# A change to a kernel

A Trainium2 kernel in raw Bass. Each change is traced through the code before it is run; then its result is given, and at the end why.

## The inputs

From the reference program:

~~~python
kernel_name = 'mk_macaron_d1_jaxref_r8_fdc018'
_drawn_inputs = setup_inputs
def setup_inputs(seed: int=0):
    np.random.seed(seed)
    _w = jnp.asarray
    def _L0_attn_setup():
        import jax, jax.numpy as jnp
        import numpy as np
        D_MODEL = 256
        N_HEADS = 16
        HEAD_DIM = D_MODEL // N_HEADS
        key = jax.random.key(seed)
        ks = jax.random.split(key, 5)
        b, l, d = (2, 256, D_MODEL)
        x = jax.random.normal(ks[0], (b, l, d), dtype=jnp.float32)
        s_qkv = 1.0 / np.sqrt(d)
        W_qkv = jax.random.uniform(ks[1], (3 * d, d), dtype=jnp.float32, minval=-s_qkv, maxval=s_qkv)
        b_qkv = jax.random.uniform(ks[2], (3 * d,), dtype=jnp.float32, minval=-s_qkv, maxval=s_qkv)
        W_out = jax.random.uniform(ks[3], (d, d), dtype=jnp.float32, minval=-s_qkv, maxval=s_qkv)
        b_out = jax.random.uniform(ks[4], (d,), dtype=jnp.float32, minval=-s_qkv, maxval=s_qkv)
        return {'x': x, 'W_qkv': W_qkv, 'b_qkv': b_qkv, 'W_out': W_out, 'b_out': b_out}
    _L0_attn_in = _L0_attn_setup()
    def _L0_ffn_setup():
        import jax, jax.numpy as jnp
        import numpy as np
        HIDDEN = 256
        N_EXPERTS = 8
        N_SHARED = 2
        TOP_K = 2
        MOE_FF = 176
        SHARED_FF = N_SHARED * MOE_FF
        SCALE = 2.5
        BATCH, SEQ = (2, 128)
        key = jax.random.key(seed)
        ks = jax.random.split(key, 8)
        s = 0.02
        return {'hidden_states': jax.random.normal(ks[0], (BATCH, SEQ, HIDDEN), jnp.float32), 'gate_w': jax.random.normal(ks[1], (N_EXPERTS, HIDDEN), jnp.float32) * s, 'shared_wg': jax.random.normal(ks[2], (SHARED_FF, HIDDEN), jnp.float32) * s, 'shared_wu': jax.random.normal(ks[3], (SHARED_FF, HIDDEN), jnp.float32) * s, 'shared_wd': jax.random.normal(ks[4], (HIDDEN, SHARED_FF), jnp.float32) * s, 'exp_wg': jax.random.normal(ks[5], (N_EXPERTS, MOE_FF, HIDDEN), jnp.float32) * s, 'exp_wu': jax.random.normal(ks[6], (N_EXPERTS, MOE_FF, HIDDEN), jnp.float32) * s, 'exp_wd': jax.random.normal(ks[7], (N_EXPERTS, HIDDEN, MOE_FF), jnp.float32) * s}
    _L0_ffn_in = _L0_ffn_setup()
    _d = {'L0_attn_x': _L0_attn_in['x'], 'L0_attn_W_qkv': _L0_attn_in['W_qkv'], 'L0_attn_b_qkv': _L0_attn_in['b_qkv'], 'L0_attn_W_out': _L0_attn_in['W_out'], 'L0_attn_b_out': _L0_attn_in['b_out'], 'L0_ffn_gate_w': _L0_ffn_in['gate_w'], 'L0_ffn_shared_wg': _L0_ffn_in['shared_wg'], 'L0_ffn_shared_wu': _L0_ffn_in['shared_wu'], 'L0_ffn_shared_wd': _L0_ffn_in['shared_wd'], 'L0_ffn_exp_wg': _L0_ffn_in['exp_wg'], 'L0_ffn_exp_wu': _L0_ffn_in['exp_wu'], 'L0_ffn_exp_wd': _L0_ffn_in['exp_wd']}
    _x0 = _d['L0_attn_x']
    _d['L0_attn_x'] = jax.random.normal(jax.random.fold_in(jax.random.key(seed), 1), (4, 1024, 256), dtype=_x0.dtype)
    del _x0
    return _d
def setup_inputs(seed=0):
    import zlib
    import numpy as np
    out = dict(_drawn_inputs(seed))
    spreads = {}
    factors = {'L0_ffn_shared_wg': 2.873,
     'L0_ffn_shared_wu': 2.839,
     'L0_ffn_shared_wd': 2.84,
     'L0_ffn_gate_w': 3.099,
     'L0_ffn_exp_wg': 2.689}
    for name, (base, spread) in spreads.items():
        noise = np.random.default_rng([zlib.crc32(name.encode()), seed]).standard_normal(out[name].shape)
        drawn = base * np.exp(spread * noise) if base else spread * noise
        out[name] = jnp.asarray(drawn.astype(out[name].dtype))
    for name, factor in factors.items():
        out[name] = (out[name] * factor).astype(out[name].dtype)
    return out
~~~

## The kernel

This version passes the check below. Parts that the changes do not touch are left out, as marked.

~~~python
from contextlib import ExitStack
import concourse.bass as bass
from concourse import mybir
ALU = mybir.AluOpType
ACT = mybir.ActivationFunctionType
AX = mybir.AxisListType
F32 = mybir.dt.float32
F32R = mybir.dt.float32r
BF16 = mybir.dt.bfloat16
I32 = mybir.dt.int32
U32 = mybir.dt.uint32
ds = bass.ds
P = 128
TOP_K = 2
PARTS = 3
# ... lines 16 to 26 left out
def since(n, k):
    return not isinstance(n, int) or n >= k
def until(n, k, total):
    return not isinstance(n, int) or n + k < total
def half(n, k):
    return n // 2 if isinstance(n, int) else (n - k % 2) // 2
# ... lines 33 to 37 left out
    def sem(name):
        made.append(nc.alloc_semaphore(f"{tag}_{name}"))
        return made[-1]
    stack.callback(clear)
    return sem
class Shapes:
    def __init__(self, x, w_up, w_down, gate):
# ... lines 45 to 54 left out
        self.HD = 16
        self.HEADS = self.D // self.HD
        self.G = self.HEADS // 4
        assert self.NS == 2 and self.NC == 2 and 2 * self.FH == self.FF and P // 2 < self.FH <= P and self.NT % 4 == 0 and self.NJ % 4 == 0
def feed_forward(nc, tag, S, X, ST, MV, ident, w_up, w_down, w_shared, gate, xn_dram, y_dram, out_dram):
    D, NT, NU, NS, FF, E, NJ, FH = S.D, S.NT, S.NU, S.NS, S.FF, S.E, S.NJ, S.FH
    NG = NT * TOP_K
    with ExitStack() as ctx:
        def sb(name, shape, dt=F32):
            return ctx.enter_context(nc.sbuf_tensor(f"{tag}_{name}", shape, dt))
# ... lines 65 to 77 left out
        NW = NT // 4
        assert NW <= NU <= NW + 2
        with ExitStack() as c1:
            sem = semaphores(nc, c1, f"{tag}1")
            def sb1(name, shape, dt=F32):
                return c1.enter_context(nc.sbuf_tensor(f"{tag}1_{name}", shape, dt))
            def ps1(name, shape):
                return c1.enter_context(nc.psum_tensor(f"{tag}1_{name}", shape, F32))
# ... lines 86 to 177 left out
            def raw_target(u, b):
                return 48 * (half(u, b) + 1) - 16 * b
# ... lines 180 to 183 left out
            def _(sp):
                sp.dma_start(GW[:, :, :], gate.rearrange("(c p) e -> p c e", p=P)).then_inc(gate_in, 16)
                def load_unit(u):
                    b = u % 2
                    if u >= 2:
                        sp.wait_ge(split_w, u - 1)
                    sp.dma_start(stage[:, b, :].rearrange("p (c f) -> p c f", c=2),
                                 w_up[:, u, :].rearrange("(c p) f -> p c f", p=P)).then_inc(raw_in[b], 16)
                    for at, rows, dst in down_parts(u):
                        src = w_shared[at:at + rows, :] if u < NS else w_down[u - NS, at:at + rows, :]
                        sp.dma_start(stageD[0:rows, b, dst, :], src).then_inc(raw_in[b], 16)
# ... lines 195 to 198 left out
                for k in range(2):
                    sp.wait_ge(xn_out[k], 16 * (NW // 2))
            @block.gpsimd
            def _(pool):
# ... lines 203 to 210 left out
                for u in range(NU):
# ... lines 212 to 216 left out
                    nc.gpsimd.tensor_tensor(WUl[:, :, wu], up, WUh[:, :, wu].bitcast(F32), ALU.subtract)
                    for _, rows, slot in down_parts(u):
# ... lines 219 to 224 left out
                        last = nc.gpsimd.tensor_tensor(lo, stageD[0:rows, b, slot, :], hi.bitcast(F32), ALU.subtract)
# ... lines 226 to 236 left out
            def _(act):
                act.wait_ge(rstd_in, 1)
                nc.scalar.activation(RSTD[:, :], RSTD[:, :], ACT.Sqrt).then_inc(rstd_out, 1)
                def x_high(w, k, i):
# ... lines 241 to 243 left out
                    nc.scalar.activation(xh[:, k, :, i * P:(i + 1) * P],
                                         ps_x[i][:, 0:D].rearrange("p (c n) -> p c n", c=2),
                                         ACT.Copy).then_inc(xh_done, 1)
                def weights_high(u, b):
                    act.wait_ge(raw_in[b], raw_target(u, b))
                    nc.scalar.activation(WUh[:, :, ds(u * (2 * FF), 2 * FF)],
                                         stage[:, b, :].rearrange("p (c f) -> p c f", c=2),
                                         ACT.Copy).then_inc(weights_hi, 1)
                    shared = isinstance(u, int) and u < NS
                    for _, rows, slot in down_parts(u if shared else NS):
# ... lines 254 to 257 left out
                        nc.scalar.activation(hi, stageD[0:rows, b, slot, :], ACT.Copy).then_inc(weights_hi, 1)
                for i in range(4):
                    x_high(0, 0, i)
                for w, k in steps(act, NW, 2):
# ... lines 262 to 264 left out
                    if until(w, 1, NW):
# ... lines 266 to 270 left out
                    nc.scalar.activation(LT[:, k, :], ps_lt[k][:, :], ACT.Copy).then_inc(lt_copied, 1)
                    weights_high(w, k)
                act.wait_ge(gate_done, NW)
                nc.scalar.activation(SC[:, :, :].rearrange("p t e -> p (t e)"), ps_gate[:, :],
                                     ACT.Sigmoid).then_inc(sig_done, 1)
                weights_high(NW, NW % 2)
                act.wait_ge(pre_done, 1)
                nc.scalar.activation(PRE[:, :], ps_count[:, 0, :], ACT.Copy).then_inc(pre_copied, 1)
                nc.scalar.activation(TOT[:, :], ps_count[:, 1, :], ACT.Copy).then_inc(pre_copied, 1)
                for u in range(NW + 1, NU):
                    weights_high(u, u % 2)
                act.wait_ge(slot_parts, 1)
                for n in range(8):
# ... lines 284 to 286 left out
                    nc.scalar.activation(TSEL[:, n % 2, :, 0, :], EQT[:, n % 2, :, :], ACT.Copy,
                                         scale=par_f[:, :]).then_inc(par_ids, 1)
            @block.vector
            def _(dve):
# ... lines 291 to 298 left out
                nc.vector.tensor_tensor(ADD[:, :], ident[0:2 * E, 0:E], ident[0:2 * E, E:2 * E], ALU.add)
                link(nc.vector.tensor_copy(GWhl[:, :, 0:E], GW[:, :, :]))
                nc.vector.tensor_tensor(GWhl[:, :, E:2 * E], GW[:, :, :], GWhl[:, :, 0:E].bitcast(F32),
                                        ALU.subtract).then_inc(gate_w, 1)
# ... lines 303 to 305 left out
                nc.vector.tensor_scalar(RSTD[:, :], MV[:, :, 1], EPS, None, ALU.add).then_inc(rstd_in, 1)
                dve.wait_ge(rstd_out, 1)
                link(nc.vector.reciprocal(RSTD[:, :], RSTD[:, :]))
                def normalise(w, k, i):
                    if since(w, 2):
                        dve.wait_ge(xT_done, 4 * w + i - 7)
                        if i == 0:
                            dve.wait_ge(xn_out[k], 16 * half(w, k))
                    t = 4 * w + i
                    nc.vector.tensor_scalar(XN[:, k, i, :], X2[:, ds(t * D, D)], MV2[:, ds(2 * t, 1)],
                                            RSTD[:, ds(t, 1)], ALU.subtract, ALU.mult).then_inc(xn_ready, 1)
                def x_low(w, k, i):
                    dve.wait_ge(xh_done, 4 * w + i + 1)
                    nc.vector.tensor_tensor(xl[:, k, :, i * P:(i + 1) * P],
                                            ps_x[i][:, 0:D].rearrange("p (c n) -> p c n", c=2),
                                            xh[:, k, :, i * P:(i + 1) * P].bitcast(F32),
                                            ALU.subtract).then_inc(xl_done, 1)
                for i in range(4):
                    normalise(0, 0, i)
                for w, k in steps(dve, NW, 2):
                    for i in range(4):
                        if until(w, 1, NW):
# ... lines 328 to 339 left out
                for k in range(TOP_K):
# ... lines 341 to 348 left out
                    if k == 0:
                        link(nc.vector.scalar_tensor_tensor(SC2[:, :, :], OH[:, 0, :, :], -4.0, SC[:, :, :],
                                                            ALU.mult, ALU.add))
                        src = SC2
                nc.vector.tensor_tensor(SEL[:, :, :].rearrange("p e t -> p t e"), OH[:, 0, :, :],
                                        OH[:, 1, :, :], ALU.add).then_inc(sel_done, 1)
                link(nc.vector.tensor_tensor(DEN[:, :], M12[:, 0, :], M12[:, 1, :], ALU.add))
                link(nc.vector.tensor_scalar(DEN[:, :], DEN[:, :], 1e-20, None, ALU.add))
# ... lines 357 to 364 left out
                link(nc.vector.tensor_tensor_scan(CUMf, ones_f[:, :], TOT[:, :], 0.0, ALU.mult, ALU.add))
                link(nc.vector.tensor_tensor(EXCf, CUMf, TOT[:, :], ALU.subtract))
                link(nc.vector.tensor_tensor(CNT[:, :], CUM[:, :, NT - 1], EXC[:, :, 0], ALU.subtract))
                link(nc.vector.tensor_scalar(CNTi[:, :], CNT[:, :], float(P - 1), None, ALU.add))
# ... lines 369 to 371 left out
                link(nc.vector.tensor_tensor_scan(CT[:, :], ones_f[:, 0:E], NTI[:, :], 0.0, ALU.mult, ALU.add))
                link(nc.vector.tensor_tensor(BASE[:, :], CT[:, :], NTI[:, :], ALU.subtract))
                link(nc.vector.scalar_tensor_tensor(BASE[:, :], BASE[:, :], float(P), EXC[:, :, 0],
                                                    ALU.mult, ALU.subtract))
                link(nc.vector.tensor_tensor(SLOTf, EXCf, PRE[:, :], ALU.add))
                link(nc.vector.tensor_tensor(SLOT[:, :, :], SLOT[:, :, :],
                                             BASE[:, :].unsqueeze(2).to_broadcast([P, E, NT]), ALU.add))
                for k in range(TOP_K):
                    link(nc.vector.tensor_tensor(EQ[:, :, :], OH[:, k, :, :],
                                                 SLOT[:, :, :].rearrange("p e t -> p t e"), ALU.mult))
                    link(nc.vector.tensor_reduce(SL[:, k, :], EQ[:, :, :], AX.X, ALU.add))
# ... lines 383 to 393 left out
                link(nc.vector.tensor_reduce(UF[:, :], GE[:, :, :], AX.X, ALU.add))
                link(nc.vector.tensor_scalar(unit_i[:, :], UF[:, :], float(E - 1), float(NS), ALU.min, ALU.add))
# ... lines 396 to 409 left out
                link(nc.vector.scalar_tensor_tensor(tok_u[:, :], tokf[:, NJ:2 * NJ], float(P), tokf[:, 0:NJ],
                                                    ALU.mult, ALU.add))
            @block.tensor
            def _(pe):
# ... lines 414 to 437 left out
                for w, k in steps(pe, NW, 2):
                    if until(w, 1, NW):
# ... lines 440 to 444 left out
                turn_logits(NW - 1, 1)
# ... lines 446 to 463 left out
def expert_stage(nc, tag, S, ident, WUh, WUl, WDh, WDl, tok_u, unit_i, xn_dram, y_dram):
    D, FF, NU, NS, NJ, FH = S.D, S.FF, S.NU, S.NS, S.NJ, S.FH
    with ExitStack() as c2:
        def sb(name, shape, dt=F32):
            return c2.enter_context(nc.sbuf_tensor(f"{tag}2_{name}", shape, dt))
        def ps(name):
            return [c2.enter_context(nc.psum_tensor(f"{tag}2_{name}{i}", [P, 512], F32)) for i in range(2)]
        sem = semaphores(nc, c2, f"{tag}2")
# ... lines 472 to 502 left out
        def _(sp):
            for j, k in steps(sp, NJ, 4):
                sp.wait_ge(y_copied, j + 1)
                sp.dma_start(y_dram[ds(j * P, P), :], YS[:, k, :]).then_inc(y_out[k], 16)
            for k in range(4):
                sp.wait_ge(y_out[k], 16 * (NJ // 4))
        @block.scalar
        def _(act):
            def y_copy(j, k):
# ... lines 512 to 514 left out
                nc.scalar.activation(YS[:, k, :], ps_y[k % 2][:, 0:D], ACT.Copy).then_inc(y_copied, 1)
            def x_high(j, k):
# ... lines 517 to 519 left out
                nc.scalar.activation(xs[0][:, k % 2, :], ps_x[k % 2][:, 0:D], ACT.Copy).then_inc(xh_done, 1)
            def h_high(j, k):
# ... lines 522 to 524 left out
                nc.scalar.activation(hs[0][:, k % 2, :], ps_h[k % 2][0:FH, 0:2 * P], ACT.Copy).then_inc(hh_done, 1)
# ... lines 526 to 541 left out
        def _(dve):
            def x_low(j, k):
                dve.wait_ge(xh_done, j + 1)
                nc.vector.tensor_tensor(xs[1][:, k % 2, :], ps_x[k % 2][:, 0:D],
                                        xs[0][:, k % 2, :].bitcast(F32), ALU.subtract).then_inc(xl_done, 1)
            def h_low(j, k):
                dve.wait_ge(hh_done, j + 1)
                nc.vector.tensor_tensor(hs[1][:, k % 2, :], ps_h[k % 2][0:FH, 0:2 * P],
                                        hs[0][:, k % 2, :].bitcast(F32), ALU.subtract).then_inc(hl_done, 1)
# ... lines 551 to 624 left out
def shared_stage(nc, tag, S, X, ST, MV, RSTD, W12, slots_u, ident, WUh, WUl, WSh, WSl, y_dram, out_dram):
# ... lines 626 to 628 left out
    with ExitStack() as c3:
        def sb(name, shape, dt=F32):
            return c3.enter_context(nc.sbuf_tensor(f"{tag}3_{name}", shape, dt))
        def ps(name):
            return [c3.enter_context(nc.psum_tensor(f"{tag}3_{name}{i}", [P, 512], F32)) for i in range(2)]
        sem = semaphores(nc, c3, f"{tag}3")
# ... lines 635 to 675 left out
        def _(sp):
            if out_dram is not None:
                for t, k in steps(sp, NT, 4):
                    sp.wait_ge(x_done, t + 1)
                    sp.dma_start(out_dram[ds(t * P, P), :], X2[:, ds(t * D, D)]).then_inc(stored, 16)
                sp.wait_ge(stored, 16 * NT)
        @block.scalar
        def _(act):
            def x_high(t, k):
# ... lines 685 to 687 left out
                nc.scalar.activation(xs[0][:, k % 2, :], ps_x[k % 2][:, 0:D], ACT.Copy).then_inc(xh_done, 1)
            def h_high(t, k):
# ... lines 690 to 692 left out
                nc.scalar.activation(hs[0][:, k % 2, :], ps_h[k % 2][:, 0:HC * P], ACT.Copy).then_inc(hh_done, 1)
# ... lines 694 to 706 left out
        def _(dve):
            nc.vector.memset(H[:, :, HF:HC * P], 0.0).then_inc(zeroed, 1)
            def normalise(t, k):
                if since(t, 4):
                    dve.wait_ge(xT_done, t - 3)
                nc.vector.tensor_scalar(XN[:, k, :], X2[:, ds(t * D, D)], MV2[:, ds(2 * t, 1)],
                                        RSTD[:, ds(t, 1)], ALU.subtract, ALU.mult).then_inc(xn_ready, 1)
            def x_low(t, k):
                dve.wait_ge(xh_done, t + 1)
                nc.vector.tensor_tensor(xs[1][:, k % 2, :], ps_x[k % 2][:, 0:D],
                                        xs[0][:, k % 2, :].bitcast(F32), ALU.subtract).then_inc(xl_done, 1)
            def h_low(t, k):
                dve.wait_ge(hh_done, t + 1)
                nc.vector.tensor_tensor(hs[1][:, k % 2, :], ps_h[k % 2][:, 0:HC * P],
                                        hs[0][:, k % 2, :].bitcast(F32), ALU.subtract).then_inc(hl_done, 1)
            def add_expert(t, k, c):
# ... lines 723 to 727 left out
                nc.vector.scalar_tensor_tensor(x_t, YG[:, k, c, :], W2[:, ds(t + c * NT, 1)], x_t,
                                               ALU.mult, ALU.add).then_inc(mixed, 1)
            def add_shared(t, k):
# ... lines 731 to 733 left out
                nc.vector.scalar_tensor_tensor(x_t, ps_y[k % 2][:, 0:D], HALF, x_t,
                                               ALU.mult, ALU.add).then_inc(x_done, 1)
# ... lines 736 to 789 left out
                    last = nc.tensor.matmul(ps_u[s][:, 0:2 * FF], xs[a][:, k % 2, c * P:(c + 1) * P],
                                            W_up[b][:, c, s * 2 * FF:(s + 1) * 2 * FF],
                                            start=i == 0, stop=i == len(plan) - 1)
                last.then_inc(up_done, 1)
            def transpose_h(t, k):
                pe.wait_ge(h_ready, 2 * t + 2)
                for c in range(HC):
                    last = nc.tensor.transpose(ps_h[k % 2][:, c * P:(c + 1) * P], H[:, k % 2, c * P:(c + 1) * P],
                                               ident[:, :])
                last.then_inc(hT_done, 1)
            def down(t, k):
                if since(t, 2):
                    pe.wait_ge(x_done, t - 1)
                pe.wait_ge(hl_done, t + 1)
                plan = split_passes(HC)
                for i, (c, a, b) in enumerate(plan):
                    rows = min(P, HF - c * P)
                    last = nc.tensor.matmul(ps_y[k % 2][:, 0:D], hs[a][0:rows, k % 2, c * P:(c + 1) * P],
                                            W_down[b][0:rows, c, :], start=i == 0, stop=i == len(plan) - 1)
                last.then_inc(y_done, 1)
            transpose_x(0, 0)
            pe.wait_ge(zeroed, 1)
            for t, k in steps(pe, NT, 4):
                up(t, k, 0)
                if until(t, 1, NT):
                    transpose_x(t + 1, (k + 1) % 4)
                if since(t, 1):
                    transpose_h(t - 1, (k - 1) % 4)
                up(t, k, 1)
                if since(t, 2):
                    down(t - 2, (k - 2) % 4)
            transpose_h(NT - 1, 3)
            down(NT - 2, 2)
            down(NT - 1, 3)
def attention(nc, S, X, ST, MV, ident, w_qkv, b_qk, b_v, w_out, b_out):
    with ExitStack() as ctx:
        V = ctx.enter_context(nc.sbuf_tensor("V", [P, S.NT, S.HEADS, S.HD + 1], F32))
        qk_dram = nc.dram_tensor("qk_scratch", (S.B, S.G, PARTS, P, S.L), BF16, kind="Internal").ap()
        x_dram = nc.dram_tensor("x_scratch", (S.T, S.D), F32, kind="Internal").ap()
        QO = [ctx.enter_context(nc.sbuf_tensor(f"QO{i}", [P, S.HEADS // S.G, S.L], BF16)) for i in range(4)]
        KO = [ctx.enter_context(nc.sbuf_tensor(f"KO{i}", [P, S.HEADS // S.G, S.L], BF16)) for i in range(4)]
        project_stage(nc, S, X, ST, MV, ident, w_qkv, b_qk, b_v, V, QO, KO, qk_dram, x_dram)
# ... lines 832 to 838 stand in the diff
    operand, src, at = (QO, q, 0) if n % 2 == 0 else (KO, kk, GF)
    eng.dma_start(operand[g % 4][part * HD:(part + 1) * HD, :, :].rearrange("e (h c) l -> e h c l", h=2),
                  qk_dram[g // S.G, g % S.G, src, at:at + GF, :]
                  .rearrange("(h e c) l -> e h c l", h=2, c=2)).then_inc(done, 16)
def project_stage(nc, S, X, ST, MV, ident, w_qkv, b_qk, b_v, V, QO, KO, qk_dram, x_dram):
    D, NT, HD, HEADS, G, L = S.D, S.NT, S.HD, S.HEADS, S.G, S.L
    GF = D // G
    W = 4 * P
    assert G == 4
    NW = S.T // W
    with ExitStack() as c:
        def sb(name, shape, dt=F32):
            return c.enter_context(nc.sbuf_tensor(f"p_{name}", shape, dt))
        def ps(name, n=2):
            return [c.enter_context(nc.psum_tensor(f"p_{name}{i}", [P, 512], F32)) for i in range(n)]
        sem = semaphores(nc, c, "p")
        WR = sb("WR", [P, 2, 3 * D])
        Wh = sb("Wh", [P, 2, 3 * D], F32R)
        Wl = sb("Wl", [P, 2, 3 * D], F32R)
        BQK = sb("BQK", [P, G])
        BV = sb("BV", [P, D])
# ... lines 860 to 866 stand in the diff
        MV2 = MV[:, :, :].rearrange("p t s -> p (t s)")
        V2 = V[:, :, :, :].rearrange("p t h e -> p (t h e)")
        weights_in = sem("weights_in")
        weights_hi = sem("weights_hi")
        weights = sem("weights")
        ones = sem("ones")
        chain = sem("chain")
        rstd_in = sem("rstd_in")
        rstd_out = sem("rstd_out")
        xn_ready = sem("xn_ready")
        xT_done = sem("xT_done")
        xh_done = sem("xh_done")
        xl_done = sem("xl_done")
        qk_done = sem("qk_done")
        part1_done = sem("part1_done")
        rest_done = sem("rest_done")
        part2_done = sem("part2_done")
# ... lines 884 to 889 stand in the diff
        block = c.enter_context(nc.Block())
        @block.sync
        def _(sp):
            sp.dma_start(WR[:, :, :], w_qkv.rearrange("(c p) f -> p c f", p=P)).then_inc(weights_in, 16)
            sp.dma_start(BQK[:, :], b_qk).then_inc(weights_in, 16)
# ... lines 895 to 928 stand in the diff
            act.wait_ge(rstd_in, 1)
            nc.scalar.activation(RSTD[:, :], RSTD[:, :], ACT.Sqrt).then_inc(rstd_out, 1)
            act.wait_ge(weights_in, 48)
            for c in (1, 0):
                nc.scalar.activation(Wh[:, c, :], WR[:, c, :], ACT.Copy).then_inc(weights_hi, 1)
            def x_high(w, k, i):
                act.wait_ge(xT_done, 4 * w + i + 1)
                if i == 0 and since(w, 2):
                    act.wait_ge(v_done, 4 * w - 4)
# ... lines 938 to 946 stand in the diff
                for g in range(G):
# ... lines 948 to 960 stand in the diff
            def link(ins):
                count[0] += 1
                ins.then_inc(chain, 1)
                dve.wait_ge(chain, count[0])
            for t in range(NT):
                last = nc.vector.bn_aggr(MV[:, t, :], ST[:, t, :])
            link(last)
            nc.vector.tensor_scalar(RSTD[:, :], MV[:, :, 1], EPS, None, ALU.add).then_inc(rstd_in, 1)
            dve.wait_ge(rstd_out, 1)
            link(nc.vector.reciprocal(RSTD[:, :], RSTD[:, :]))
            dve.wait_ge(weights_in, 48)
            dve.wait_ge(ones, 1)
            def normalise(w, i):
                if since(w, 1):
                    dve.wait_ge(xT_done, 4 * w + i - 3)
                t = 4 * w + i
                nc.vector.tensor_scalar(XN[:, i, :], X2[:, ds(t * D, D)], MV2[:, ds(2 * t, 1)],
                                        RSTD[:, ds(t, 1)], ALU.subtract, ALU.mult).then_inc(xn_ready, 1)
            def x_low(w, k, i):
                dve.wait_ge(xh_done, 4 * w + i + 1)
                nc.vector.tensor_tensor(xs[1][:, k, :, i * P:(i + 1) * P],
                                        ps_x[i % 2][:, 0:D].rearrange("p (c n) -> p c n", c=2),
                                        xs[0][:, k, :, i * P:(i + 1) * P].bitcast(F32),
                                        ALU.subtract).then_inc(xl_done, 1)
            for i in range(4):
                normalise(0, i)
            dve.wait_ge(weights_hi, 2)
            nc.vector.tensor_tensor(Wl[:, 0, :], WR[:, 0, :], Wh[:, 0, :].bitcast(F32),
                                    ALU.subtract).then_inc(weights, 1)
            for i in range(4):
                x_low(0, 0, i)
            normalise(1, 0)
            for w, k in steps(dve, NW, 2):
                for g in range(G):
                    if g + 1 < G and until(w, 1, NW):
                        normalise(w + 1, g + 1)
                    if g + 1 == G and until(w, 2, NW):
                        normalise(w + 2, 0)
                    if until(w, 1, NW):
                        x_low(w + 1, 1 - k, g)
                    dve.wait_ge(part1_done, G * w + g + 1)
# ... lines 1002 to 1008 stand in the diff
                        V2[:, ds(t * (HEADS * (HD + 1)), HEADS * (HD + 1))]
                        .rearrange("p (h e) -> p h e", h=HEADS)[:, :, 0:HD],
                        ps_v[g % 2][:, 0:D].rearrange("p (h e) -> p h e", h=HEADS),
                        BV[:, :].rearrange("p (h e) -> p h e", h=HEADS), ALU.add).then_inc(v_copied, 1)
        @block.tensor
        def _(pe):
            Ws = (Wh, Wl)
            def transpose_x(w, i):
                pe.wait_ge(xn_ready, 4 * w + i + 1)
                if i >= 2 or since(w, 1):
                    pe.wait_ge(xl_done, 4 * w + i - 1)
                for c in range(2):
                    last = nc.tensor.transpose(ps_x[i % 2][:, c * P:(c + 1) * P],
                                               XN[:, i, c * P:(c + 1) * P], ident[:, :])
                last.then_inc(xT_done, 1)
            for i in range(4):
                transpose_x(0, i)
            pe.wait_ge(weights, 2)
            for w, k in steps(pe, NW, 2):
                pe.wait_ge(xl_done, 4 * w + 4)
                for g in range(G):
                    if until(w, 1, NW):
                        transpose_x(w + 1, g)
                    if g >= 2 or since(w, 1):
                        pe.wait_ge(rest_done, G * w + g - 1)
                    for i, (c, a, b) in enumerate(split_passes(2)):
                        wt = Ws[a][:, c, 2 * g * GF:2 * (g + 1) * GF]
                        last = nc.tensor.matmul(ps_qk[g % 2][:, :], wt, xs[b][:, k, c, :], start=i == 0, stop=i == 5)
                    last.then_inc(qk_done, 1)
                    if g >= 2 or since(w, 1):
                        pe.wait_ge(v_copied, 4 * w + g - 1)
                    for i, (c, a, b) in enumerate(split_passes(2)):
                        last = nc.tensor.matmul(ps_v[g % 2][:, 0:D], xs[a][:, k, c, g * P:(g + 1) * P],
                                                Ws[b][:, c, 2 * D:3 * D], start=i == 0, stop=i == 5)
                    last.then_inc(v_done, 1)
def softmax_stage(nc, S, ident, V, ATT, QO, KO, qk_dram):
    D, NT, HD, HEADS, G, L = S.D, S.NT, S.HD, S.HEADS, S.G, S.L
    NG = S.B * G
    NQ = L // P
    W = 512
    GH = HEADS // G
    GF = D // G
    V1 = HD + 1
    R = len(PAIRS) * HD
    RM = R + PARTS
    STRIPS = [slice(j * P // 4, (j + 1) * P // 4) for j in range(4)]
    SCALE = float(HD) ** -0.5
    NEG = -1e30
    B_STEPS = [(hf, i) for hf in range(2) for i in range(4 * hf + 4)]
    NB = len(B_STEPS)
    DIAGONAL = [n for n, (hf, i) in enumerate(B_STEPS) if i >= 4 * hf]
    A_UNITS = []
    for i in range(NQ):
        for s in range(1 + i // 4):
            keys = min((i + 1) * P - s * W, W)
            wide = W // keys
# ... lines 1065 to 1074 left out
    UNITS = [(n, h) for n in range(NB) for h in range(GH)]
    AHEAD = NA - 27
    a_order = [(1, v) for v in range(AHEAD, NA)] + [(2, v) for v in range(AHEAD)]
    v_order = [(1, n) for n in range(NB - V_LATE, NB)] + [(0, n) for n in range(NB - V_LATE)]
    A_AT, V_AT, USES = {}, {}, []
# ... lines 1080 to 1087 left out
    def slot_use(g, k, what, ahead, index=0):
        at = USES.index((what, ahead, index))
        if not isinstance(g, int):
            return FIRST - 1 + NU * g + at, (FIRST - 1 + NU * k + at) % SLOTS_A
        q = FIRST + sum(0 <= n + use[1] < NG for n in range(g + 1) for use in USES[:at if n == g else NU])
# ... lines 1093 to 1107 left out
    LOAD = 2 * len(PAIRS) * 16
    PLACE = PARTS * 16
    assert GH == 4 and D // G == 64 and GH * NB % RING == 0 and NB * 2 % SLOTS == 0 and NB == 2 * len(PAIRS)
    assert not a_order and not v_order and NU == NA + 3 and sum(map(sum, A_AFTER)) == NA
    with ExitStack() as c:
        def sb(name, shape, dt=F32):
            return c.enter_context(nc.sbuf_tensor(f"s_{name}", shape, dt))
        def ps(name, shape):
            return c.enter_context(nc.psum_tensor(f"s_{name}", shape, F32))
        sem = semaphores(nc, c, "s")
# ... lines 1118 to 1120 left out
        PR = sb("PR", [P, SLOTS, 2, W])
        MX = sb("MX", [P, GH, NQ, 2])
        NM = sb("NM", [P, GH * NQ])
        NMT = sb("NMT", [GH * NQ, P])
        NMR = sb("NMR", [GH * NQ, P])
        NMS = sb("NMS", [GH * NQ, PARTS, P], BF16)
        OS = sb("OS", [P, W])
        RC = sb("RC", [P, 2, 4, GH])
        identb = sb("identb", [P, P], BF16)
        zero_b = sb("zero_b", [P, GH, P], BF16)
        neg = sb("neg", [P, GH, P], BF16)
        ps_a = [ps(f"ps_a{i}", [P, W]) for i in range(SLOTS_A)]
        ps_b = [ps(f"ps_b{i}", [P, W]) for i in range(RING)]
        ps_o = ps("ps_o", [P, W])
        ATT2 = ATT[:, :, :].rearrange("p t d -> p (t d)")
        V2 = V[:, :, :, :].rearrange("p t h e -> p t (h e)")
        consts = sem("consts")
        presets = sem("presets")
        values = sem("values")
        operands = ring("operands", 4)
        a_done = sem("a_done")
        slot_read = sem("slot_read")
        max_ready = sem("max_ready")
        maxT_done = sem("maxT_done")
        max1_done = sem("max1_done")
        rest_done = sem("rest_done")
        max2_done = sem("max2_done")
        max3_done = sem("max3_done")
        max_rows = ring("max_rows", 4)
        b_done = sem("b_done")
        exp_done = sem("exp_done")
        masked = sem("masked")
        pv_done = sem("pv_done")
        o_copied = sem("o_copied")
        oT_done = sem("oT_done")
        recip = sem("recip")
        block = c.enter_context(nc.Block())
        def turn(g, k, back):
            return g - back, (k - back) % 4
        @block.sync
        def _(sp):
            def place_max(g):
                k = g % 4
# ... lines 1164 to 1169 stand in the diff
                    if g + 3 < NG:
                        if NB * g + n > 0:
                            sp.wait_ge(pv_done, NB * g + n)
                        load_operand(sp, S, QO, KO, qk_dram, g + 3, n, operands[(g + 3) % 4])
                    if n == MAX_N and g + 1 < NG:
                        place_max(g + 1)
        @block.gpsimd
        def _(pool):
            nc.gpsimd.memset(zero_b[:, :, :], 0.0).then_inc(consts, 1)
            pool.wait_ge(consts, 1)
            nc.gpsimd.affine_select(out=neg[:, :, :], in_=zero_b[:, :, :], compare_op=ALU.is_ge, fill=NEG, base=0,
                                    pattern=[[0, GH], [-1, P]], channel_multiplier=1).then_inc(consts, 1)
            nc.gpsimd.tensor_copy(identb[:, :], ident[:, :]).then_inc(consts, 1)
            def split_max(g):
                pool.wait_ge(slot_read, max_slot(g, g % 4)[0] + 1)
                if g >= 1:
                    pool.wait_ge(max_rows[(g - 1) % 4], PLACE * ((g - 1) // 4 + 1))
                nc.gpsimd.tensor_copy(NMS[:, 0, :], NMT[:, :]).then_inc(max1_done, 1)
                pool.wait_ge(max1_done, g + 1)
                nc.gpsimd.tensor_tensor(NMR[:, :], NMT[:, :], NMS[:, 0, :], ALU.subtract).then_inc(rest_done, 1)
                pool.wait_ge(rest_done, g + 1)
                nc.gpsimd.tensor_copy(NMS[:, 1, :], NMR[:, :]).then_inc(max2_done, 1)
                pool.wait_ge(max2_done, g + 1)
                nc.gpsimd.tensor_tensor(NMS[:, 2, :], NMR[:, :], NMS[:, 1, :], ALU.subtract).then_inc(max3_done, 1)
            def prepare(g):
                if g >= 4:
                    pool.wait_ge(pv_done, NB * (g - 3))
                batch = V2[:, ds(g // G * NQ, NQ), g % G * GH * V1:(g % G + 1) * GH * V1]
                nc.gpsimd.tensor_copy(VG[g % 4][:, :, :], batch).then_inc(values, 1)
            for g in range(3):
                prepare(g)
            split_max(0)
            for g in range(NG):
                k = g % 4
                for n in range(NB):
                    if n in DIAGONAL:
                        for pair in range(2):
                            u = 2 * n + pair
                            pool.wait_ge(exp_done, GH * NB * g + 2 * u + 2)
                            tile = PR[:, u % SLOTS, :, 0:P]
                            nc.gpsimd.affine_select(out=tile, in_=tile, compare_op=ALU.is_ge, fill=0.0, base=0,
                                                    pattern=[[0, 2], [1, P]], channel_multiplier=-1)\
# ... lines 1212 to 1217 left out
        def _(act):
            def copy_output(g, hf):
                act.wait_ge(pv_done, NB * g + (4 if hf == 0 else NB))
                if hf == 1 or since(g, 1):
                    act.wait_ge(oT_done, 2 * g + hf)
                nc.scalar.activation(OS[:, :], ps_o[:, :], ACT.Copy).then_inc(o_copied, 1)
            for g, k in steps(act, NG, 4):
                for n, h in UNITS:
                    hf, i = B_STEPS[n]
                    lo = max(0, i * P - hf * W)
                    u = GH * n + h
                    act.wait_ge(b_done, GH * NB * g + u + 1)
                    if h == 0 and (n >= SLOTS // 2 or since(g, 1)):
                        act.wait_ge(pv_done, NB * g + n + 1 - SLOTS // 2)
                    nc.scalar.activation(PR[:, u // 2 % SLOTS, u % 2, 0:W - lo], ps_b[u % RING][:, lo:W], ACT.Exp,
# ... lines 1233 to 1239 left out
        def _(dve):
# ... lines 1241 to 1263 left out
            def normalise(g, k, hf):
                turned = ps_a[out_slot(g, k, hf)[1]][:, :].rearrange("p (j h r) -> p j h r", j=4, h=GH)
                dve.wait_ge(oT_done, 2 * g + hf + 1)
                nc.vector.reciprocal(RC[:, hf, :, :], turned[:, :, :, HD]).then_inc(recip, 1)
                dve.wait_ge(recip, 2 * g + hf + 1)
                half_rows = ATT2[:, ds((quarter(g, k) * NQ + 4 * hf) * D, 4 * D)].rearrange("p (j d) -> p j d", j=4)
                nc.vector.tensor_tensor(
                    half_rows[:, :, k * GF:(k + 1) * GF].rearrange("p j (h e) -> p j h e", h=GH),
                    turned[:, :, :, 0:HD], RC[:, hf, :, :].unsqueeze(3).to_broadcast([P, 4, GH, HD]),
# ... lines 1273 to 1279 left out
            for g, k in steps(dve, NG, 4):
                for at in UNITS:
                    if at == OUT_1 and since(g, 1):
                        normalise(*turn(g, k, 1), 1)
                    if at == OUT_0:
                        normalise(g, k, 0)
                    if at == MAX_AT and until(g, 1, NG):
                        copy_max(g + 1, (k + 1) % 4)
                    for ahead, v in A_AT[at]:
# ... lines 1289 to 1294 left out
        def _(pe):
            def a_unit(g, k, v):
# ... lines 1297 to 1299 left out
                if v == 0 and since(g, EARLY):
                    pe.wait_ge(operands[k], LOAD * (quarter(g, k) + (k >= EARLY)))
# ... lines 1302 to 1308 left out
                for h in range(h0, h0 + heads):
                    at = (h - h0) * keys
                    for strip in STRIPS:
                        last = nc.tensor.matmul(ps_a[slot][strip, at:at + keys],
                                                QO[k][0:R, h, i * P + strip.start:i * P + strip.stop],
                                                KO[k][0:R, h, s * W:s * W + keys], start=not diagonal,
# ... lines 1315 to 1321 left out
            def b_unit(g, k, n, h):
                hf, i = B_STEPS[n]
                lo = max(0, i * P - hf * W)
# ... lines 1325 to 1327 left out
                if u >= RING or since(g, 1):
                    pe.wait_ge(exp_done, GH * NB * g + u + 1 - RING)
                for strip in STRIPS:
                    last = nc.tensor.matmul(ps_b[u % RING][strip, lo:W],
                                            KO[k][0:RM, h, i * P + strip.start:i * P + strip.stop],
                                            QO[k][0:RM, h, hf * W + lo:(hf + 1) * W], start=True, stop=True)
                last.then_inc(b_done, 1)
            def v_step(g, k, n):
                hf, i = B_STEPS[n]
                lo = max(0, i * P - hf * W)
# ... lines 1338 to 1341 left out
                pe.wait_ge(exp_done, GH * NB * g + GH * (n + 1))
                if n in DIAGONAL:
                    pe.wait_ge(masked, 2 * len(DIAGONAL) * g + 2 * DIAGONAL.index(n) + 2)
                for h in range(GH):
                    last = nc.tensor.matmul(ps_o[32 * h:32 * h + V1, lo:W], VG[k][:, i, h * V1:(h + 1) * V1],
                                            PR[:, (2 * n + h // 2) % SLOTS, h % 2, 0:W - lo],
# ... lines 1348 to 1363 left out
            for g, k in steps(pe, NG, 4):
                for at in UNITS:
                    b_unit(g, k, *at)
                    for back, n in V_AT[at]:
                        if since(g, back):
                            v_step(*turn(g, k, back), n)
                    if at == OUT_1 and since(g, 1):
                        turn_output(*turn(g, k, 1), 1)
                    if at == OUT_0:
                        turn_output(g, k, 0)
                    if at == MAX_AT and until(g, 1, NG):
                        turn_max(g + 1, (k + 1) % 4)
                    for ahead, v in A_AT[at]:
                        if until(g, ahead, NG):
                            a_unit(g + ahead, (k + ahead) % 4, v)
            for n in range(NB - V_LATE, NB):
                v_step(NG - 1, 3, n)
            turn_output(NG - 1, 3, 1)
def output_stage(nc, S, X, ST, ident, w_out, b_out, x_dram):
    D, NT = S.D, S.NT
    with ExitStack() as c:
        def sb(name, shape, dt=F32):
            return c.enter_context(nc.sbuf_tensor(f"o_{name}", shape, dt))
        def ps(name):
            return [c.enter_context(nc.psum_tensor(f"o_{name}{i}", [P, 512], F32)) for i in range(4)]
        sem = semaphores(nc, c, "o")
# ... lines 1390 to 1400 left out
        NW = NT // 4
        x_in = [sem(f"x_in{i}") for i in range(NW)]
        weights_in = sem("weights_in")
        weights = sem("weights")
# ... lines 1405 to 1414 left out
        def _(sp):
            sp.dma_start(WR[:, :, :], w_out.rearrange("(c p) f -> p c f", p=P)).then_inc(weights_in, 16)
            sp.dma_start(BO[:, :], b_out.rearrange("(a f) -> a f", a=1).to_broadcast([P, D])).then_inc(weights_in, 16)
            for w in range(NW):
                tiles = slice(4 * w, 4 * w + 4)
                sp.dma_start(XI[:, tiles, :], x_tiles[:, tiles, :]).then_inc(x_in[w], 16)
        @block.gpsimd
        def _(pool):
            pool.wait_ge(weights_in, 32)
            for w in range(NW):
                pool.wait_ge(x_in[w], 16)
                tiles = XI[:, 4 * w:4 * w + 4, :]
                nc.gpsimd.tensor_tensor(tiles, tiles, BO[:, :].unsqueeze(1).to_broadcast([P, 4, D]),
                                        ALU.add).then_inc(biased, 1)
        @block.scalar
        def _(act):
            def fix_rows(t, k):
                if since(t, 4):
                    act.wait_ge(xT_done, t - 3)
                nc.scalar.activation(AT[:, k, :], X2[:, ds(t * D, D)], ACT.Copy).then_inc(row_ready, 1)
            def x_high(t, k):
# ... lines 1436 to 1438 left out
                nc.scalar.activation(xs[0][:, k, :], ps_x[k][:, 0:D], ACT.Copy).then_inc(xh_done, 1)
# ... lines 1440 to 1448 left out
        def _(dve):
            dve.wait_ge(weights_in, 32)
            nc.vector.tensor_copy(Ws[0][:, :, :], WR[:, :, :]).then_inc(weights, 1)
            dve.wait_ge(weights, 1)
            nc.vector.tensor_tensor(Ws[1][:, :, :], WR[:, :, :], Ws[0][:, :, :].bitcast(F32),
                                    ALU.subtract).then_inc(weights, 1)
            def x_low(t, k):
                dve.wait_ge(xh_done, t + 1)
                nc.vector.tensor_tensor(xs[1][:, k, :], ps_x[k][:, 0:D], xs[0][:, k, :].bitcast(F32),
                                        ALU.subtract).then_inc(xl_done, 1)
# ... lines 1459 to 1461 left out
            for t, k in steps(dve, NT, 4):
# ... lines 1463 to 1470 left out
                nc.vector.tensor_tensor(x_t, ps_y[k][:, 0:D], XI2[:, ds(t * D, D)], ALU.add).then_inc(x_done, 1)
# ... lines 1472 to 1476 left out
        def _(pe):
# ... lines 1478 to 1484 left out
            pe.wait_ge(weights, 2)
# ... lines 1486 to 1495 left out
def macaron(nc, x, w_up, w_down, w_shared, gate, w_qkv, b_qk, b_v, w_out, b_out, out):
    S = Shapes(x, w_up, w_down, gate)
    x_rows = x.rearrange("b l d -> (b l) d")
    out_rows = out.rearrange("b l d -> (b l) d")
    with ExitStack() as ctx:
# ... lines 1501 to 1512 left out
        with nc.Block() as block:
            @block.sync
            def _(sp):
                for n in range(4):
                    sp.dma_start(X[:, tiles(n), :], x_tiles[:, tiles(n), :]).then_inc(x_in[n], 16)
# ... lines 1518 to 1568 left out
~~~

## The check

Each version is built for the chip and then run in the instruction-level simulator with its race detector on. The run must end, and the outputs must be finite and agree with the reference within bounds. A version can fail by a data race, a semaphore race, a deadlock, NaN or inf, wrong values, a read of memory that it has not written, or a refusal by the build. The simulator fills memory that was never written with NaN and refuses most reads of bytes that still belong to an earlier tile.

## Change 1, to the kernel above

~~~diff
--- before.py
+++ after.py
@@ -832,7 +832,7 @@
         softmax_stage(nc, S, ident, V, X, QO, KO, qk_dram)
         output_stage(nc, S, X, ST, ident, w_out, b_out, x_dram)
 PAIRS = ((0, 0), (0, 1), (1, 0), (1, 1), (0, 2), (2, 0))
-EARLY = 3
+EARLY = 2
 def load_operand(eng, S, QO, KO, qk_dram, g, n, done):
     HD, GF = S.HD, S.D // S.G
     part, (q, kk) = n // 2, PAIRS[n // 2]
@@ -860,7 +860,8 @@
         RSTD = sb("RSTD", [P, NT])
         XN = sb("XN", [P, 4, D])
         xs = [sb("xh", [P, 2, 2, W], F32R), sb("xl", [P, 2, 2, W], F32R)]
-        QK = sb("QK", [P, G, PARTS, W], BF16)
+        QK = sb("QK", [P, 2, G, PARTS, W], BF16)
+        ONE = sb("ONE", [len(PAIRS) * HD, P], BF16)
         REST = sb("REST", [P, 2, W])
         ps_x, ps_qk, ps_v = ps("ps_x"), ps("ps_qk"), ps("ps_v")
         X2 = X[:, :, :].rearrange("p t d -> p (t d)")
@@ -884,6 +885,7 @@
         part3_done = sem("part3_done")
         x_out = sem("x_out")
         early_in = sem("early_in")
+        filled = sem("filled")
         qk_out = [sem(f"qk_out{i}") for i in range(G)]
         v_done = sem("v_done")
         v_copied = sem("v_copied")
@@ -895,34 +897,36 @@
             sp.dma_start(BV[:, :], b_v.rearrange("(a f) -> a f", a=1)
                          .to_broadcast([P, D])).then_inc(weights_in, 16)
             sp.dma_start(x_dram.rearrange("(t p) d -> p t d", p=P), X[:, :, :]).then_inc(x_out, 16)
+            sp.wait_ge(ones, 2)
+            for k in range(4):
+                sp.dma_start(KO[k][len(PAIRS) * HD:len(PAIRS) * HD + PARTS, :, :], ONE[:, :]).then_inc(filled, 16)
             loads = [(g, n) for g in range(EARLY) for n in range(2 * len(PAIRS))]
             for n in range(NW * G):
                 w, g = n // G, n % G
-                for at, m in loads[3 * (n - 10):3 * (n - 9)] if n >= 10 else ():
+                for at, m in loads[n - 8:n - 7] if n >= 8 else ():
                     if m == 0:
                         sp.wait_ge(qk_out[at], 32)
                     load_operand(sp, S, QO, KO, qk_dram, at, m, early_in)
                 cols = slice(w % 2 * W, (w % 2 + 1) * W)
                 sp.wait_ge(part3_done, n + 1)
                 sp.dma_start(qk_dram[w // 2, g, :, :, cols].rearrange("t p l -> p t l"),
-                             QK[:, g, :, :]).then_inc(qk_out[g], 16)
+                             QK[:, w % 2, g, :, :]).then_inc(qk_out[g], 16)
             for i in range(G):
                 sp.wait_ge(qk_out[i], 16 * NW)
             sp.wait_ge(x_out, 16)
             sp.wait_ge(early_in, 16 * len(loads))
+            sp.wait_ge(filled, 16 * 4)
         @block.gpsimd
         def _(pool):
             nc.gpsimd.memset(V[:, :, :, HD:HD + 1], 1.0).then_inc(ones, 1)
+            nc.gpsimd.memset(ONE[:, :], 1.0).then_inc(ones, 1)
             pool.wait_ge(weights_hi, 1)
             nc.gpsimd.tensor_tensor(Wl[:, 1, :], WR[:, 1, :], Wh[:, 1, :].bitcast(F32),
                                     ALU.subtract).then_inc(weights, 1)
-            pool.wait_ge(weights, 2)
-            for k in range(4):
-                nc.gpsimd.memset(KO[k][len(PAIRS) * HD:len(PAIRS) * HD + PARTS, :, :], 1.0).then_inc(ones, 1)
-                pool.wait_ge(ones, k + 2)
             for n in range(NW * G):
                 pool.wait_ge(part2_done, n + 1)
-                nc.gpsimd.tensor_tensor(QK[:, n % G, 2, :], REST[:, n % 2, :], QK[:, n % G, 1, :],
+                parts = QK[:, n // G % 2, n % G, :, :]
+                nc.gpsimd.tensor_tensor(parts[:, 2, :], REST[:, n % 2, :], parts[:, 1, :],
                                         ALU.subtract).then_inc(part3_done, 1)
         @block.scalar
         def _(act):
@@ -938,9 +942,9 @@
                 nc.scalar.activation(xs[0][:, k, :, i * P:(i + 1) * P],
                                      ps_x[i % 2][:, 0:D].rearrange("p (c n) -> p c n", c=2),
                                      ACT.Copy).then_inc(xh_done, 1)
-            def part_2(n, g):
+            def part_2(n, k, g):
                 act.wait_ge(rest_done, n + 1)
-                nc.scalar.activation(QK[:, g, 1, :], REST[:, g % 2, :], ACT.Copy).then_inc(part2_done, 1)
+                nc.scalar.activation(QK[:, k, g, 1, :], REST[:, g % 2, :], ACT.Copy).then_inc(part2_done, 1)
             for i in range(4):
                 x_high(0, 0, i)
             for w, k in steps(act, NW, 2):
@@ -948,13 +952,13 @@
                     if until(w, 1, NW):
                         x_high(w + 1, 1 - k, g)
                     act.wait_ge(qk_done, G * w + g + 1)
-                    if since(w, 1):
-                        act.wait_ge(qk_out[g], 16 * w)
-                    nc.scalar.activation(QK[:, g, 0, :], ps_qk[g % 2][:, :], ACT.Identity,
+                    if since(w, 2):
+                        act.wait_ge(qk_out[g], 16 * (w - 1))
+                    nc.scalar.activation(QK[:, k, g, 0, :], ps_qk[g % 2][:, :], ACT.Identity,
                                          bias=BQK[:, g:g + 1]).then_inc(part1_done, 1)
                     if g >= 1 or since(w, 1):
-                        part_2(G * w + g - 1, (g - 1) % G)
-            part_2(G * NW - 1, G - 1)
+                        part_2(G * w + g - 1, k if g >= 1 else 1 - k, (g - 1) % G)
+            part_2(G * NW - 1, 1, G - 1)
         @block.vector
         def _(dve):
             count = [0]
@@ -1002,7 +1006,7 @@
                     if g >= 2 or since(w, 1):
                         dve.wait_ge(part3_done, G * w + g - 1)
                     nc.vector.scalar_tensor_tensor(REST[:, g % 2, :], ps_qk[g % 2][:, :], BQK[:, g:g + 1],
-                                                   QK[:, g, 0, :], ALU.add, ALU.subtract).then_inc(rest_done, 1)
+                                                   QK[:, k, g, 0, :], ALU.add, ALU.subtract).then_inc(rest_done, 1)
                     t = 4 * w + g
                     dve.wait_ge(v_done, t + 1)
                     nc.vector.tensor_tensor(
@@ -1164,6 +1168,9 @@
                 for r, ready in enumerate((max1_done, max2_done, max3_done)):
                     sp.wait_ge(ready, g + 1)
                     sp.dma_start(QO[k][R + r:R + r + 1, :, :], NMS[:, r, :]).then_inc(max_rows[k], 16)
+            for g in range(EARLY, 3):
+                for n in range(NB):
+                    load_operand(sp, S, QO, KO, qk_dram, g, n, operands[g])
             place_max(0)
             for g in range(NG):
                 for n in range(NB):
~~~

### Trace

**1. The hunks in order.**
- `EARLY` goes from 3 to 2. It sizes `loads`, the softmax preloads and the `operands` wait.
- `QK` gains a leading dimension of 2, and `ONE` [96, 128] BF16 is new.
- The semaphore `filled` is new.
- SP: four DMAs `ONE` to `KO[k][96:99]`, a new slice of `loads`, and stores taken from `QK[:, w % 2, g]`.
- Pool: a memset of `ONE` is added, the four `KO` memsets and their waits are removed, and part 3 is re-indexed.
- ACT: parts 1 and 2 are re-indexed, and the `qk_out` wait becomes `since(w, 2)`, `16 * (w - 1)`.
- DVE: `QK[:, k, g, 0, :]` is read.
- Softmax SP: loads for g = 2.

**2. Sizes.** T = 4096, so NW = 8, NT = 32, G = 4 and NG = 16. `QK` grows from 12288 to 24576 bytes per partition.

The visible live set is X 32768, V 34816, QO and KO 65536, WR/Wh/Wl 18432, BQK 16, BV 1024, RSTD 128, XN 4096, xs 16384, QK 24576, ONE 256 and REST 4096. That totals 202128 bytes. ST, MV and ident should add about 1.5 KiB, though their allocations are left out. The Trainium skill's SBUF page gives about 208 KiB usable, which is 212992. Roughly 9 KiB remains, so space is not a visible problem.

**3. The fill of the ones rows.** `KO[k][96:99, :, :]` has 3·4·1024 = 12288 elements, and `ONE` has 96·128 = 12288. The shapes differ. Is that legal? `place_max` already issues `sp.dma_start(QO[k][R + r:R + r + 1, :, :], NMS[:, r, :])`, 4·1024 from 32·128, so dissimilar shapes of equal count do build. Every value is 1.0, so element order cannot matter.

`ONE` is written by `nc.gpsimd.memset(ONE[:, :], 1.0).then_inc(ones, 1)`, and SP waits `ones` at 2 first. `load_operand` writes rows `part * HD:(part + 1) * HD`, at most 0..95, so it is disjoint from rows 96..98. `sp.wait_ge(filled, 16 * 4)` is the full total of four DMAs. The rows are complete before SP leaves the block.

**4. `ones` and the removed Pool waits.** DVE waits `ones` at 1, and now a second memset can increment before that wait is read. Can the second increment meet it early? Both memsets are on Pool. Each Q7 core is strict FIFO, and an instruction completes when all eight cores are done, so the second cannot complete before the first. `ones` ≥ 1 therefore still means V's memset is finished.

The removed `pool.wait_ge(weights, 2)` guarded no part-3 operand, since part 3 has its own `part2_done` wait. PE has its own `pe.wait_ge(weights, 2)`.

**5. Indexing of `QK`.** For n = 0, part 1 writes half 0, g 0. For n = 4 (w = 1) it writes half 1, g 0. For n = 8 it returns to half 0.

At w = 1, g = 0, part 2 is called with n = 3, `1 - k` = 0 and g = 3, which is the half of w = 0. The last call, `part_2(31, 1, 3)`, has w = 7 and half 1. Pool uses `n // G % 2`, which gives 0 for n = 3, 1 for n = 4 and 1 for n = 31. SP uses `w % 2`, and DVE uses k. All agree.

**6. The early loads.** `loads` holds 24 pairs, and n = 8..31 takes one each, so all 24 are issued. At n = 8, (0, 0) waits `qk_out[0]` at 32. SP has issued exactly the stores n = 0 and n = 4 on it, so 32 is the full total.

At n = 20, (1, 0) waits `qk_out[1]` at 32, with stores n = 1, 5, 9, 13 and 17 issued. What bounds the incomplete ones? Store 17 follows part 1 of w = 4, which waited for 48. That bound rests on the ACT wait, examined in step 8.

**7. Softmax side.** g = 2 is loaded by SP on `operands[2]`: 12 DMAs, 192. `a_unit` for g = 2 waits `LOAD * (0 + 1)` = 192. For g = 3 it is also 192. For g = 4, k = 0 and quarter 1 give 192, the first use of `operands[0]`. For g = 6 it is 384. The load for g = 6 is issued at g = 3 behind `pv_done`, after g = 2 was consumed. The counts match.

**8. Reuse of a `QK` half.** ACT now has:
`if since(w, 2): act.wait_ge(qk_out[g], 16 * (w - 1))`.
SP increments `qk_out[g]` by 16 per store. At w = 2, g = 0, ACT must know that store n = 0 has finished reading half 0, so it waits for 16.

Which stores can have incremented by then? Store n = 4 is issued after `sp.wait_ge(part3_done, 5)` alone. Part 3 of n = 4 needs parts 1 and 2 of n = 4, and part 1 at w = 1 no longer waits for `qk_out[0]`. SP itself first waits on `qk_out[0]` at n = 8, after issuing store 4. So nothing makes store 0 complete before store 4 is issued.

Both DMAs can be in flight on one semaphore, and ACT's wait asks for the first 16 of up to 32.

**9. Does queue order help?** Both stores are issued from SP. The Trainium skill's DMA page says completion is not FIFO per issuing engine. It says each DMA's 16 is made of separate per-engine increments, and that two DMAs in flight on one semaphore can pass a wait before the first has landed. Its rule is one semaphore per in-flight slot.

Here store 4's early increments can supply part of the 16 while an engine of store 0 is still reading `QK[:, 0, 0]`. ACT would then overwrite part 0.

**10. Later trips.** At w = 5, g = 2, the wait is 64. Stores w = 0..3 should supply it, but store w = 4 can be in flight beside store w = 3. At w = 7 the wait is 96, with store 6 beside store 5. Every trip from w = 2 has the same ambiguity. In the old code, `16 * w` at trip w demanded every issued store, so only one was ever outstanding on a `qk_out[g]`.

**11. Weighing.** The fill, indices, softmax counts and visible space close. The fault is the `qk_out[g]` wait at w = 2, which increments of two unordered stores can meet. It comes from program structure, not timing. A possible overwrite of `QK` is its consequence, so the semaphore report is expected first. The remaining doubt is whether the detector credits stores of one queue with an order. The forecast is a semaphore race.

Verdict before the run: it fails with a semaphore race (chance of passing: 12 in 100).

### Result

The version failed with a semaphore race.

~~~text
SemaphoreRace: Activation (I-5938) waits for semaphore $125 p_qk_out0 >= 16, which can be met by SP (I-5682) (incremented it to 16) and also by SP (I-5690) (incremented it to 32): on hardware the wait may pass after either.
~~~

## Trying a fix

Step 8 found it: `p_qk_out0 >= 16` is the Activation wait at w = 2, g = 0; SP I-5682 and I-5690 match the stores n = 0 and n = 4. Each half of `QK` needs its own semaphore per group, and SP's early-load and closing waits must follow.

~~~diff
--- before.py
+++ after.py
@@ -887,5 +887,5 @@
         early_in = sem("early_in")
         filled = sem("filled")
-        qk_out = [sem(f"qk_out{i}") for i in range(G)]
+        qk_out = [[sem(f"qk_out{b}_{i}") for i in range(G)] for b in range(2)]
         v_done = sem("v_done")
         v_copied = sem("v_copied")
@@ -906,12 +906,14 @@
                 for at, m in loads[n - 8:n - 7] if n >= 8 else ():
                     if m == 0:
-                        sp.wait_ge(qk_out[at], 32)
+                        for b in range(2):
+                            sp.wait_ge(qk_out[b][at], 16)
                     load_operand(sp, S, QO, KO, qk_dram, at, m, early_in)
                 cols = slice(w % 2 * W, (w % 2 + 1) * W)
                 sp.wait_ge(part3_done, n + 1)
                 sp.dma_start(qk_dram[w // 2, g, :, :, cols].rearrange("t p l -> p t l"),
-                             QK[:, w % 2, g, :, :]).then_inc(qk_out[g], 16)
+                             QK[:, w % 2, g, :, :]).then_inc(qk_out[w % 2][g], 16)
             for i in range(G):
-                sp.wait_ge(qk_out[i], 16 * NW)
+                for b in range(2):
+                    sp.wait_ge(qk_out[b][i], 16 * (NW // 2))
             sp.wait_ge(x_out, 16)
             sp.wait_ge(early_in, 16 * len(loads))
@@ -954,5 +956,5 @@
                     act.wait_ge(qk_done, G * w + g + 1)
                     if since(w, 2):
-                        act.wait_ge(qk_out[g], 16 * (w - 1))
+                        act.wait_ge(qk_out[k][g], 16 * half(w, k))
                     nc.scalar.activation(QK[:, k, g, 0, :], ps_qk[g % 2][:, :], ACT.Identity,
                                          bias=BQK[:, g:g + 1]).then_inc(part1_done, 1)
~~~

At trip w, `16 * half(w, k)` counts every store issued from that half: 16 at w = 2 and 3, 48 at w = 6 and 7. The next store on that semaphore follows this wait through `part3_done`. The early load of g = 1 waits for 16 on both halves, and later stores are ordered after those counted. Four more semaphores are needed. A second fault in the softmax loads or the `ones` counts could still show, but the counts close there. Chance of passing: 87 in 100.

The patched version passed the check.

The run confirms the split: with a semaphore per half and group, no wait can be met by a store that it does not count on, and the check reports no second fault. It does not show how the patched version behaves on a chip, where it was not run. The patch cures the fault and adds no order beyond what reuse of a half needs. It costs four more semaphores. The early-load and closing hunks were not tested alone.

## Why change 1 failed

A wait that the increments of two unordered DMAs can meet does not say which DMA has landed. The message states this, and the Trainium skill's DMA page agrees: two DMAs in flight on one semaphore can pass a wait before the first has landed. Before the change, `16 * w` from w = 1 demanded every issued store. A chip could overwrite a half that store 0 is still reading (not run).

The trace in hindsight. The trace's forecast was right. Step 8 decided it, and step 10 recounts correctly: 64 at w = 5, 96 at w = 7. Its last claim, that every trip from w = 2 has the same ambiguity, does not hold for every group: at w = 3, g = 0 it is absent. SP waits for 32 on `qk_out[0]` before it issues store 8, with only stores 0 and 4 issued, so store 8 comes after both and cannot feed the ACT wait for 32. Groups 1 to 3 have no such wait at that point, and there the ambiguity stands. Step 7 leans on `quarter`, whose definition is left out. Step 6 left the load wait of 32 at n = 20 resting on the ACT wait, with five stores issued; step 11 did not return to it. The patch splits that wait too, into 16 per half. The result settles step 11's doubt for this wait: the increments of these two stores on one semaphore get no credit for order from sharing a queue. The patched version keeps the ones fill, the `ones` counts and the larger `QK`, so those closures held in the simulator.

To carry over. When a buffer gains a second half so that two DMA stores may be in flight, check whether they share a semaphore. A wait for part of the issued increments is sound only if each increment that it does not count is ordered after the wait, or after the increments that it counts. The patched load wait of 16 at n = 20 is sound in this way, though later stores on the same semaphores have been issued.
